# Transformer block: causal self-attention, cross-attention, top-two mixture of experts

A Trainium2 kernel in raw Bass, and a series of changes to it. Each change is traced through the code, then its result is given.

The first block runs self-attention and then cross-attention as 64 steps, one per head pair and group of four token tiles; each engine has its own instruction stream. The tensor engine leaves scores, values and output sums in the four PSUM tensors `psS`, `psT`, `psA` and `psW`, and the scalar and vector engines move them out, splitting operands into high and low parts for `product`. The second block runs 16 token units (the matmuls of the first one are issued in the first block) and 16 shared-expert units listed in `UNITS`, scatters hidden rows by indirect DMA into `hs`, pushes 39 slot tiles through `w2s`, and gathers the results back from `ys`. Semaphores order everything: counts such as `ab_mm`, `h_done`, `h_lo`, `proj_mm` and `shared_added` rise by one per finished instruction or group, and each reader waits for the count that covers its data.

## The inputs

The reference program's inputs, by name, type and shape:

~~~text
x: float32 [16, 128, 256]
ctx_1024: float32 [16, 128, 256]
L0_attn_Wq: float32 [256, 1024]
L0_attn_Wk: float32 [256, 1024]
L0_attn_Wv: float32 [256, 1024]
L0_attn_Wr: float32 [1024, 256]
L0_xattn_w_q: float32 [256, 1024]
L0_xattn_w_k: float32 [256, 1024]
L0_xattn_w_v: float32 [256, 1024]
L0_xattn_w_o: float32 [1024, 256]
L0_ffn_w_in: float32 [1024, 256]
L0_ffn_w_out: float32 [256, 512]
L0_ffn_w1: float32 [1024, 256]
L0_ffn_w2: float32 [8, 256, 512]
L0_ffn_wg: float32 [2, 256]
L0_ffn_we: float32 [8, 256]
L0_ffn_gb: float32 [2]
L0_ffn_eb: float32 [8]
~~~

## The kernel

This version passes the check below. Parts that the changes do not touch are left out, as marked.

~~~python
from contextlib import ExitStack
import concourse.bass as bass
from concourse import mybir
F32 = mybir.dt.float32
F32R = mybir.dt.float32r
ACT = mybir.ActivationFunctionType
ALU = mybir.AluOpType
AX = mybir.AxisListType
P = 128
B, S, D = 16, 128, 256
HEADS, HD = 16, 64
INNER = HEADS * HD
HID = 512
GROUPS, PER_GROUP = 2, 4
NE = GROUPS * PER_GROUP
NG = GROUPS + NE
TOP_K = 2
EPS = 1e-5
MASK = -50.0
SCALE = HD ** -0.5
LARGE = 3e38
TPG = 4
GT = TPG * P
NGRP = B // TPG
KT = D // P
PAIRS = HEADS // 2
HT = HID // P
CHUNK = KT * INNER
WARM = 13
STAGES = 3
CHOICES = TOP_K
NT = (CHOICES * B * S + NE * (P - 1)) // P
SLOTS = NT * P
LOADS = 6
YGS = 12
BIG = 65536.0
BUFS = 3
HSLOTS = 12
def build(nc, x, ctxT, wq, wk, wv, wr, xq, xk, xv, xr, w1, win, wout, w2, wgate, bgate, out):
    ctx = ExitStack()
    with ctx:
        def sem(name):
            return ctx.enter_context(nc.semaphore(name))
        def sb(name, shape, dt=F32, stack=ctx):
            return stack.enter_context(nc.sbuf_tensor(name, shape, dt))
        def ps(name):
            return ctx.enter_context(nc.psum_tensor(name, [P, 2, 512], F32))
# ... lines 48 to 97 left out
        hs = nc.dram_tensor("hs", [SLOTS, HID], F32, kind="Internal").ap()
        ys = nc.dram_tensor("ys", [SLOTS, D], F32, kind="Internal").ap()
        w2_raw = nc.dram_tensor("w2_raw", [HT, P, NE * D], F32, kind="Internal").ap()
        def flat(ap):
            return ap.rearrange("p a b -> p (a b)")
        def rows(g):
            return xres[:, bass.ds(g * TPG, TPG), :]
        def row_tile(g, t):
            return flat(xres[:, bass.ds(g * TPG + t, 1), :])
        def product(o, lhs, rhs, start, stop, **kw):
# ... lines 108 to 110 left out
            return nc.tensor.matmul(o, ll, rh, start=False, stop=stop, **kw)
        def ln_stats(dve, g, row_g, loaded=()):
            for t in range(TPG):
                if loaded:
                    dve.wait_ge(loaded[t], 16)
                nc.vector.bn_stats(bnst[:, t, :], row_tile(row_g, t)).then_inc(bn_done, 1)
            dve.wait_ge(bn_done, (g + 1) * TPG)
            dve.sem_inc(bn_seen, 1)
            for t in range(TPG):
                nc.vector.bn_aggr(mv[:, t, :], bnst[:, t, :]).then_inc(mv_done, 1)
# ... lines 121 to 144 left out
        def z_transposes(pe, g, banks):
            pe.wait_ge(z_done, (g + 1) * TPG)
            for k in range(KT):
                for t in range(TPG):
                    mm = nc.tensor.transpose(banks[:, k, t * P:(t + 1) * P], z[:, t, k * P:(k + 1) * P], ident[:])
                mm.then_inc(zT_mm, 1)
        def z_split_hi(act, g, banks, hi=None):
            hi = zhi if hi is None else hi
            for k in range(KT):
                act.wait_ge(zT_mm, g * KT + k + 1)
                nc.scalar.activation(hi[:, k, :], banks[:, k, :], ACT.Copy).then_inc(z_hi, 1)
        def z_split_lo(dve, g, banks, split=None):
            hi, lo = split or (zhi, zlo)
            for k in range(KT):
# ... lines 159 to 161 left out
        def residual(dve, G, sub):
            dve.wait_ge(proj_mm, (G + 1) * PAIRS)
            for i in range(2):
                half = flat(xres[:, bass.ds((G - sub * NGRP) * TPG + 2 * i, 2), :])
                r = nc.vector.tensor_tensor(half, psA[:, i, :], half, ALU.add)
            r.then_inc(res_done, 1)
        L0 = 2 * NGRP
        ORDER = (1, 2, 0, 3)
        def gate_logits(pe, n, z_g, bank):
            pe.wait_ge(z_lo, (n + L0 + 1) * KT)
            for k in range(KT):
                mm = product(psW[0:NG, bank, :], (gws[0][:, k, :], gws[1][:, k, :]), (z_g[0][:, k, :], z_g[1][:, k, :]),
# ... lines 174 to 192 left out
        PIECES = [f"{w} {half}" for w, half in
# ... lines 194 to 198 left out
        BY_POOL = ("wk upper", "wr lower", "wr upper", "xv upper", "xr lower", "xk upper", "xr upper",
                   "w1 lower")
        def wait_lo(eng, name):
            before = PIECES[:PIECES.index(name) + 1]
            by_pool = sum(n in BY_POOL for n in before)
            if name in BY_POOL:
                eng.wait_ge(w_lo_pool, by_pool)
            else:
                eng.wait_ge(w_lo, len(before) - by_pool)
        def piece(n, shape):
            return stage[:, n % STAGES, 0:shape[1] * shape[2]].rearrange("p (a b) -> p a b", a=shape[1])
        def load(sp, n, src):
            if n >= STAGES:
                wait_lo(sp, PIECES[n - STAGES])
            sp.dma_start(piece(n, src.shape), src).then_inc(stage_in[n % STAGES], 16)
# ... lines 214 to 240 left out
        H_AT = (6, 7, 8, 9, 10, 11, 0, 1, 2, 3, 4, 5)
# ... lines 242 to 244 left out
        with att:
# ... lines 246 to 263 left out
            Q, K, V = 0, 1, 2
            HC, HP = INNER // 2, PAIRS // 2
# ... lines 266 to 273 left out
            N_SELF = len(pieces)
# ... lines 275 to 277 left out
            N_ATT = len(pieces)
# ... lines 279 to 281 left out
            SWAPS = {(0, 0): ("wq upper", "wr lower"), (0, 1): ("wk upper",), (0, 2): ("wr upper",),
                     (NGRP - 1, 3): ("xq lower",), (NGRP - 1, 4): ("xk lower",), (NGRP - 1, 5): ("xv lower",),
                     (NGRP - 1, 7): ("xv upper",), (NGRP, 0): ("xr lower", "xq upper"), (NGRP, 1): ("xk upper",),
                     (NGRP, 2): ("xr upper",), (2 * NGRP - 1, 3): ("w1 lower",), (2 * NGRP - 1, 5): ("w1 upper",)}
            assert len(pieces) == PIECES.index("wout")
            STEPS = 2 * NGRP * PAIRS
            PEEL = 3
            LN_AT = PEEL
            GATE_AT = (2 * NGRP - 1, 4)
            N_CONST = 4
            head_rows = [slice(h * HD, (h + 1) * HD) for h in range(2)]
            def swaps(G, j):
                return [(PIECES.index(n), n in BY_POOL) for n in SWAPS.get((G, j), ())] if isinstance(G, int) else []
            block = att.enter_context(nc.Block())
            @block.sync
            def _(sp):
                xv_ = x.rearrange("(g t p) d -> g p t d", p=P, t=TPG)
                for t in range(TPG):
                    sp.dma_start(xres[:, t, :], xv_[0][:, t, :]).then_inc(x_first[t], 16)
                for n in range(STAGES):
                    load(sp, n, pieces[n][0])
                ctx_v = ctxT.rearrange("(k p) t -> p k t", p=P)
                sp.dma_start(graw[:], k_rows(wgate)).then_inc(gate_in, 16)
                sp.dma_start(gbias[:], bgate).then_inc(gate_in, 16)
                for n in range(STAGES, 2 * STAGES):
                    load(sp, n, pieces[n][0])
                for g in range(1, NGRP):
                    sp.dma_start(xres[:, g * TPG:(g + 1) * TPG, :], xv_[g]).then_inc(x_in[g - 1], 16)
                for n in range(2 * STAGES, N_SELF):
                    load(sp, n, pieces[n][0])
                sp.wait_ge(zeroed, 3)
                sp.dma_start(hs.rearrange("(t p) d -> p t d", p=P),
                             above[:].unsqueeze(1).broadcast_to([P, NT, HID])).then_inc(slots_zero, 16)
                sp.dma_start(w2_raw, w2.rearrange("(k p) n -> k p n", p=P)).then_inc(w2_copied, 16)
                sp.dma_start(craw, ctx_v[:, :, 0:GT]).then_inc(ctx_in, 16)
                for n in range(N_SELF, N_ATT):
                    load(sp, n, pieces[n][0])
                for g in range(1, NGRP):
                    sp.wait_ge(c_lo, g)
                    sp.dma_start(craw, ctx_v[:, :, g * GT:(g + 1) * GT]).then_inc(ctx_in, 16)
                sp.wait_ge(c_lo, NGRP)
                for n in range(N_ATT, len(pieces)):
                    load(sp, n, pieces[n][0])
                load(sp, len(pieces), late_sources[0])
                sp.wait_ge(slots_zero, 16)
            @block.gpsimd
            def _(pool):
# ... lines 329 to 338 left out
                pool.wait_ge(consts, N_CONST)
                def step(G, j, after):
                    s = G * PAIRS + j
                    for i in range(2):
# ... lines 343 to 381 left out
                for j in range(PEEL, PAIRS):
                    step(2 * NGRP - 1, j, 2)
                    if j == LN_AT + 1:
                        nc.gpsimd.memset(earlier[:], 1.0).then_inc(ffn_ones, 1)
                        nc.gpsimd.memset(before[:].bitcast(F32), 1.0).then_inc(ffn_ones, 1)
                        nc.gpsimd.memset(ones[:].bitcast(F32), 1.0).then_inc(ffn_ones, 1)
                    if j == LN_AT + 2:
                        pool.wait_ge(ffn_ones, 3)
                        nc.gpsimd.affine_select(out=earlier[:], in_=earlier[:], compare_op=ALU.is_gt, fill=0.0, base=0,
                                                pattern=[[1, NE], [-1, NE]], channel_multiplier=0).then_inc(ffn_consts, 1)
                        nc.gpsimd.affine_select(out=before[:], in_=before[:].bitcast(F32), compare_op=ALU.is_gt, fill=0.0,
                                                base=0, pattern=[[1, P]], channel_multiplier=-1).then_inc(ffn_consts, 1)
                nc.gpsimd.iota(thresholds[:], pattern=[[P, B]], base=0, channel_multiplier=0,
                               allow_small_or_imprecise_dtypes=True).then_inc(ffn_consts, 1)
                nc.gpsimd.iota(slot_ids[:], pattern=[[1, NT]], base=0, channel_multiplier=0,
                               allow_small_or_imprecise_dtypes=True).then_inc(ffn_consts, 1)
            @block.scalar
            def _(act):
                act.preload_act_table(ACT.Exp)
                def split_context(cg):
                    act.wait_ge(ctx_in, (cg + 1) * 16)
                    nc.scalar.activation(flat(chi[:]), flat(craw), ACT.Copy).then_inc(c_hi, 1)
                def q_copy(G, j):
                    act.wait_ge(qk_mm, 2 * (G * PAIRS + j) + 1)
                    nc.scalar.activation(q[:], psW[:, Q, :], ACT.Copy).then_inc(q_copied, 1)
                def v_copy(G, half, t, bank):
                    act.wait_ge(v_mm, G * 2 * TPG + half * TPG + t + 1)
                    nc.scalar.activation(v[:, t, half * HC:(half + 1) * HC], psW[:, bank, :], ACT.Copy).then_inc(v_copied, 1)
                def pT_copy(s):
                    act.wait_ge(pT_mm, 2 * s - 1)
                    nc.scalar.activation(pT[:, 0, :], psT[:, 0, :], ACT.Copy).then_inc(pT0_copied, 1)
                def oT_split(s, parity):
                    act.wait_ge(oT_mm, s)
                    nc.scalar.activation(flat(oT[0][:, parity, :, :]), psT[:, 1, :], ACT.Copy).then_inc(oT_hi, 1)
                def step(G, j, after, depth=2):
                    s = G * PAIRS + j
                    if depth > 1:
# ... lines 419 to 421 left out
                    for i in range(2):
# ... lines 423 to 428 left out
                        e.then_inc(exp_done, 1)
                        if i == 0 and (j + 1 < PAIRS or after < 2):
                            q_copy(G, j + 1)
                        elif i == 0:
                            gate_bias(act, 0, q, 0)
                            gate_bias(act, 1, kt, 1)
                    if j == PAIRS - 2 and after == 1:
                        act.wait_ge(qk_mm, 2 * (s + 2))
                        split_context(G + 1 - NGRP)
# ... lines 438 to 492 left out
            def _(dve):
                def k_copy(G, j):
                    dve.wait_ge(qk_mm, 2 * (G * PAIRS + j) + 2)
                    nc.vector.tensor_copy(kt[:], psW[:, K, :]).then_inc(k_copied, 1)
                def pT_copy(s):
                    dve.wait_ge(pT_mm, 2 * s)
                    nc.vector.tensor_copy(pT[:, 1, :], psT[:, 1, :]).then_inc(pT1_copied, 1)
# ... lines 500 to 503 left out
                def step(G, j, after, causal=True, depth=2, sub=0):
                    s = G * PAIRS + j
                    row_g = G + 1 - after * NGRP
                    for i in range(2):
                        if i and depth > 1:
# ... lines 509 to 511 left out
                        if causal:
                            dve.sem_inc(s_seen, 1)
                            for n in range(TPG):
                                sc = psS[:, i, n * P:(n + 1) * P]
                                m = nc.vector.tensor_tensor_reduce(sc, sc, mask[:], 1.0, LARGE, ALU.add, ALU.min,
                                                                   nmin[:, i * TPG + n:i * TPG + n + 1])
                        else:
                            m = nc.vector.tensor_reduce(nmin[:, r], psS[:, i, :].rearrange("p (n k) -> p n k", k=P),
                                                        AX.X, ALU.min)
                        m.then_inc(min_done, 1)
                    if after == 2 and j >= LN_AT:
                        n = {LN_AT: 0, LN_AT + 1: 1, PAIRS - 2: 2, PAIRS - 1: 3}.get(j, 0)
                        if j > LN_AT and n:
                            ln_rows(dve, L0 + n - 1, ORDER[n - 1])
                        if j == LN_AT or 0 < n < 3:
                            dve.wait_ge(res_done, NGRP + ORDER[n] + 2)
                            ln_stats(dve, L0 + n, ORDER[n])
                    elif j == LN_AT:
                        if after:
                            dve.wait_ge(res_done, (G + 2 - NGRP if isinstance(G, int) else NGRP) + 1)
                        ln_stats(dve, G + 1, row_g)
                    for i in range(2):
                        dve.wait_ge(exp_done, 2 * s + i + 1)
                        r = slice(i * TPG, (i + 1) * TPG)
                        nc.vector.reciprocal(rsum[:, r], psums[:, r]).then_inc(recip_done, 1)
                        if i == 0 and (j + 1 < PAIRS or after < 2):
                            k_copy(G, j + 1)
                        if i == 0 and depth > 0:
                            pT_copy(s)
                    if j == 1 and not (isinstance(G, int) and G == 0):
                        residual(dve, G - 1, sub)
                    if after < 2 and j == PAIRS - 2:
                        z_split_lo(dve, G + 1, psW)
                    if after == 2 and j >= PAIRS - 3:
                        n = j - (PAIRS - 3)
                        z_split_lo(dve, L0 + n, psW, z_of[ORDER[n]])
                    for n, by_pool in swaps(G, j):
                        _, hi, lo, scale = pieces[n]
                        if not by_pool:
                            weights_lo(dve, n, lo, hi, scale)
                    if isinstance(G, int) and (G, j) == GATE_AT:
                        dve.wait_ge(g_hi, 1)
                        nc.vector.tensor_tensor(gws[1][:], graw[:], gws[0][:].bitcast(F32),
                                                ALU.subtract).then_inc(g_lo, 1)
                def first_lo(n):
                    weights_lo(dve, n, pieces[n][2], pieces[n][1], pieces[n][3])
                dve.sem_inc(res_done, 1)
                ln_stats(dve, 0, 0, x_first)
                ln_rows(dve, 0, 0)
                first_lo(Q)
# ... lines 562 to 591 left out
            def _(pe):
# ... lines 593 to 595 left out
                def qk_project(sub, G, j):
                    jj = j % PAIRS
                    sources = [(zhi, zlo), (chi, clo) if sub == 1 else (zhi, zlo)]
                    if jj == 0:
                        g = G + j // PAIRS
                    half = "lower" if jj < HP else "upper"
                    if jj % HP == 0:
                        wait_lo(pe, f"{'wx'[sub]}q {half}")
                    if j == 1:
                        pe.wait_ge(v_copied, G * 2 * TPG + TPG)
                    elif 3 <= j <= TPG + 2:
                        pe.wait_ge(v_copied, G * 2 * TPG + TPG + j - 2)
                    for n, (hi, lo) in enumerate(sources):
                        if n == K and jj % HP == 0:
                            wait_lo(pe, f"{'wx'[sub]}k {half}")
                            if sub == 1 and jj == 0:
                                pe.wait_ge(c_lo, g + 1 - NGRP)
                        for k in range(KT):
                            if n == Q and jj == 0:
                                pe.wait_ge(z_lo, g * KT + k + 1)
                            c = slice(jj * P, (jj + 1) * P)
                            mm = product(psW[:, n, :], (wh[n][:, k, c], wl[n][:, k, c]), (hi[:, k, :], lo[:, k, :]),
                                         k == 0, k == KT - 1)
                        mm.then_inc(qk_mm, 1)
# ... lines 620 to 627 left out
                def v_first_half(sub, G):
                    wait_lo(pe, f"{'wx'[sub]}v lower")
                    for t in range(TPG):
                        if t < 2:
                            pe.wait_ge((q_copied, k_copied)[t], G * PAIRS + 1)
                        else:
                            pe.wait_ge(v_copied, G * 2 * TPG + t - 1)
                        v_project(sub, 0, t, t % 2)
# ... lines 636 to 654 left out
                def weighted_values(s, j):
                    pe.wait_ge(pT0_copied, s)
                    pe.wait_ge(pT1_copied, s)
                    for b in range(TPG):
                        keys = slice(b * P, (b + 1) * P)
                        for h, r in enumerate(head_rows):
                            c = slice(j * P + h * HD, j * P + (h + 1) * HD)
                            mm = nc.tensor.matmul(psT[r, 1, keys], v[:, b, c], pT[:, h, keys], start=True, stop=True,
                                                  skip_group_check=True)
                    mm.then_inc(oT_mm, 1)
                def out_project(j, parity):
                    for t in range(TPG):
                        mm = product(psA[:, t // 2, (t % 2) * D:(t % 2 + 1) * D], tuple(o[:, parity, t, :] for o in oT),
                                     (wo_hi[:, j, :], wo_lo[:, j, :]), j == 0 and t % 2 == 0, j == PAIRS - 1,
                                     skip_group_check=True)
                    mm.then_inc(proj_mm, 1)
                def step(sub, G, j, after, depth=2):
# ... lines 672 to 675 left out
                    if j + 1 < PAIRS:
                        if after == 2 and j == PAIRS - 2:
                            pe.wait_ge(z_lo, (L0 + 1) * KT)
                        qk_project(sub, G, j + 1)
                    elif after < 2:
                        qk_project(after, G, j + 1)
                    else:
                        pe.wait_ge(gate_in, 32)
                        pe.wait_ge(g_lo, 1)
                        pe.wait_ge(z_lo, (L0 + 2) * KT)
                        for n in range(2):
                            gate_logits(pe, n, z_of[ORDER[n]], n)
                    if depth > 0:
                        p_transposes(s, 1, first=depth == 1)
                    if depth > 1:
                        if j == 2:
                            pe.wait_ge(res_done, G + 1)
                            wait_lo(pe, f"{'wx'[sub]}r lower")
                        if j == HP + 2:
                            wait_lo(pe, f"{'wx'[sub]}r upper")
                        out_project((j - 2) % PAIRS, j % 2)
                    if 1 <= j <= TPG:
                        pe.wait_ge(q_copied, s + 2)
                        if j == 1:
                            wait_lo(pe, f"{'wx'[sub]}v upper")
                        v_project(sub, 1, j - 1, 0)
                    if j == PAIRS - 2 or after == 2 and j == PAIRS - 3:
                        pe.wait_ge(q_copied, s + 2)
                        pe.wait_ge(k_copied, s + 2)
                    if after < 2 and j == PAIRS - 2:
                        z_transposes(pe, G + 1, psW)
                    if after == 2 and j >= PAIRS - 3:
                        if j == PAIRS - 1:
                            pe.wait_ge(gate_biased, 2)
                        z_transposes(pe, L0 + j - (PAIRS - 3), psW)
                    if j == PAIRS - 1 and after < 2:
                        v_first_half(after, G + 1)
                    if depth > 0:
                        if j == 1:
                            pe.wait_ge(v_copied, G * 2 * TPG + TPG)
                        if j == HP + 1:
                            pe.wait_ge(v_copied, G * 2 * TPG + 2 * TPG)
                        weighted_values(s, (j - 1) % PAIRS)
                z_transposes(pe, 0, psW)
                qk_project(0, 0, 0)
                v_first_half(0, 0)
                for j in range(PEEL):
                    step(0, 0, j, 0, depth=j)
                with pe.Fori(0, NGRP - 1) as G:
                    for j in range(PEEL, PAIRS):
                        step(0, G, j, 0)
                    for j in range(PEEL):
                        step(0, G + 1, j, 0)
# ... lines 729 to 740 left out
                p_transposes(STEPS, 1)
                out_project(PAIRS - 2, 0)
                gate_logits(pe, 2, z_of[ORDER[2]], 0)
                gate_transposes(pe, 0, q)
                gate_transposes(pe, 1, kt)
# ... lines 746 to 748 left out
                for k in range(KT):
                    token_half(psS, z_of[ORDER[0]], 0, 0, k)
                weighted_values(STEPS, PAIRS - 1)
                for k in range(KT):
                    mm = token_half(psS, z_of[ORDER[0]], 0, 1, k)
                mm.then_inc(ab_mm, 1)
                pe.wait_ge(oT_lo, STEPS)
# ... lines 756 to 758 left out
        with ffn:
# ... lines 760 to 791 left out
            low, high, match1, match2 = scratch(above, 0), scratch(above, 1), scratch(ties, 0), scratch(ties, 1)
            full = above[:, 2 * B * NE:3 * B * NE].rearrange("p (e t) -> p e t", t=B)
            before_e = above[:, 3 * B * NE:3 * B * NE + NE * NE].rearrange("p (a b) -> p a b", a=NE)
            passed = logitsT[0:1, 0:NT * NE].rearrange("p (i e) -> p i e", e=NE)
            H_ORDER = [g * TPG + t for g in ORDER for t in range(TPG)]
            S_ORDER = (3, 0, 1, 2)
            AHEAD = B - 2
            OUT_ORDER = [g * TPG + t for g in S_ORDER for t in range(TPG)]
            def h_slot(T):
                n = H_ORDER.index(T)
                if n < HSLOTS:
                    return chunk(H_AT[n])
                if n < HSLOTS + 2:
                    return flat(z[:, 2 * (n - HSLOTS):2 * (n - HSLOTS) + 2, :])
                return (above, ties)[n - HSLOTS - 2][:]
            slots_ps = psW[:, 0, 0:(B + 1) * NE].rearrange("p (t e) -> p t e", e=NE)
            ABS = [psS, psT]
            T_BANKS = [psS[:, 0, :], psS[:, 1, :], psW[:, 0, :]]
            Y_BANKS = [psT[:, 0, 0:D], psT[:, 1, 0:D], psW[:, 1, 0:D]]
            def hT(n, i):
                b = i % BUFS
                return w1s[n][:, b // 2, (b % 2) * HID:(b % 2 + 1) * HID].rearrange("p (k t) -> p k t", k=HT)
            def hl(i):
                return chunk(i % LOADS)
            def y_rows(i):
                return z[:, i % BUFS, :]
            def yg(n):
                return chunk(LOADS + n % YGS // 2)[:, (n % 2) * D:(n % 2 + 1) * D]
            GSTEPS = 19
            N0 = PIECES.index("wout")
            late = [(late_sources[0], wouts[0][:], wouts[1][:])]
            W2_PARTS = [(k, slice(c * INNER, (c + 1) * INNER)) for k in range(HT) for c in range(2)]
            ROUND = (range(0, 3 * TPG), range(3 * TPG, B))
            UNITS = [f"H{T}" for T in H_ORDER] + [f"S{g}{m}" for g in S_ORDER for m in range(HT)]
            BEHIND = UNITS.index("S00")
            S_UNITS = [n for n in UNITS if n[0] == "S"]
            def s_before(u):
                return sum(n[0] == "S" for n in UNITS[:u])
            block2 = ffn.enter_context(nc.Block())
            @block2.sync
            def _(sp):
                sp.wait_ge(w2_copied, 16)
                for k in range(HT):
                    sp.dma_start(w2s[1][:, k, :].bitcast(F32), w2_raw[k]).then_inc(w2_in[k], 16)
                sp.wait_ge(scattered, B * CHOICES * 16)
                def load_slots(i):
                    if i >= LOADS:
                        sp.wait_ge(hT_mm, i - LOADS + 1)
                    sp.dma_start(hl(i), hs[i * P:(i + 1) * P, :]).then_inc(hl_in[i % LOADS], 16)
                for i in range(LOADS):
                    load_slots(i)
                for i in range(NT):
                    if i + LOADS < NT:
                        load_slots(i + LOADS)
                    sp.wait_ge(y_copied, i + 1)
                    sp.dma_start(ys[i * P:(i + 1) * P, :], y_rows(i)).then_inc(y_out[i % BUFS], 16)
                for i, T in enumerate(OUT_ORDER):
                    if T // TPG == S_ORDER[-1]:
                        sp.wait_ge(shared_added, 2 * NGRP)
                    sp.wait_ge(added, CHOICES * (i + 1))
                    sp.dma_start(out[T * P:(T + 1) * P, :], xres[:, T, :]).then_inc(stored, 16)
                sp.wait_ge(stored, 16 * B)
            @block2.gpsimd
            def _(pool):
                ln_scale(pool, L0 + 3)
                pool.wait_ge(slots_zero, 16)
                pool.wait_ge(slots_known, 1)
                for u, T in enumerate(H_ORDER):
                    pool.wait_ge(h_done, u + 1)
                    for c in range(CHOICES):
                        d = nc.gpsimd.indirect_dma_start(
                            hs[:, :], bass.IndirectOffsetOnAxis(ap=slot[:, c, T:T + 1], axis=0), h_slot(T), None,
                            bounds_check=SLOTS - 1, oob_is_err=False)
                        d.then_inc(scattered, 16)
                for b in range(BUFS):
                    pool.wait_ge(y_out[b], (NT // BUFS) * 16)
                for n in range(B * CHOICES):
                    if n >= YGS:
                        pool.wait_ge(added, n - YGS + 1)
                    T, c = OUT_ORDER[n // CHOICES], n % CHOICES
                    nc.gpsimd.indirect_dma_start(
                        yg(n), None, ys[:, :], bass.IndirectOffsetOnAxis(ap=slot[:, c, T:T + 1], axis=0),
                        bounds_check=SLOTS - 1, oob_is_err=False).then_inc(yg_in[n % YGS], 16)
            @block2.scalar
            def _(act):
                def unit(u):
                    act.wait_ge(ab_mm, u + 1)
                    if u >= 2:
                        if UNITS[u - 2][0] == "S":
                            act.wait_ge(h_lo, s_before(u - 1))
                        else:
                            act.wait_ge(h_done, u - 1)
                    nc.scalar.activation(silu[:, u % 2, :], ABS[u % 2][:, 0, :], ACT.Silu).then_inc(silu_done, 1)
                def split(name):
                    u, g, m = UNITS.index(name), int(name[1]), int(name[2])
                    act.wait_ge(h_done, u + 1)
                    if S_ORDER.index(g):
                        act.wait_ge(shared_mm, S_ORDER.index(g))
                    nc.scalar.activation(hids[0][:, m, :], silu[:, u % 2, :], ACT.Copy).then_inc(h_hi, 1)
                def w2_hi_part(i):
                    k, c = W2_PARTS[i]
                    act.wait_ge(w2_in[k], 16)
                    nc.scalar.activation(w2s[0][:, k, c], w2s[1][:, k, c].bitcast(F32), ACT.Copy).then_inc(w2_hi, 1)
# ... lines 895 to 901 left out
                unit(2)
                z_split_hi(act, 3 + L0, psW, zs[3][0])
                act.preload_act_table(ACT.Exp)
                exps(0)
# ... lines 906 to 910 left out
                unit(5)
                unit(6)
                weights_hi(act, N0, late[0][1])
                unit(7)
                for u in range(8, 16):
                    unit(u)
                    if u < 14:
                        w2_hi_part(u - 8)
                unit(UNITS.index("S30"))
                for m in range(HT - 1):
                    unit(UNITS.index(f"S3{m}") + 1)
                    split(f"S3{m}")
                split("S33")
                w2_hi_part(6)
                w2_hi_part(7)
                def expert_hi(i):
                    act.wait_ge(hT_mm, i + 1)
                    if i >= BUFS:
                        act.wait_ge(y_mm, i - BUFS + 1)
                    nc.scalar.activation(flat(hT(0, i)), T_BANKS[i % BUFS], ACT.Copy).then_inc(hT_hi, 1)
                def copy_rows(i):
                    act.wait_ge(y_mm, i + 1)
                    if i >= BUFS:
                        act.wait_ge(y_out[i % BUFS], 16 * (i // BUFS))
# ... lines 935 to 937 left out
                for i in range(NT):
                    if i + 2 < NT:
                        expert_hi(i + 2)
                    copy_rows(i)
                unit(BEHIND)
                for u in range(BEHIND + 1, len(UNITS)):
                    unit(u)
                    split(UNITS[u - 1])
                split(UNITS[-1])
            @block2.vector
            def _(dve):
# ... lines 949 to 1025 left out
                def unit(u):
                    name = UNITS[u]
                    dve.wait_ge(silu_done, u + 1)
                    if name[0] == "H":
                        T = int(name[1:])
                        if u >= HSLOTS + 2:
                            dve.wait_ge(weights_known, 2)
                        elif u < HSLOTS and H_AT[u] in (4, 5):
                            wait_lo(dve, "wout")
                        dst = h_slot(T)
                    else:
                        dst = silu[:, u % 2, :]
                    nc.vector.tensor_tensor(dst, ABS[u % 2][:, 1, :], silu[:, u % 2, :], ALU.mult).then_inc(h_done, 1)
                def split(name):
                    u, m = UNITS.index(name), int(name[2])
                    dve.wait_ge(h_hi, S_UNITS.index(name) + 1)
                    nc.vector.tensor_tensor(hids[1][:, m, :], silu[:, u % 2, :], hids[0][:, m, :].bitcast(F32),
                                            ALU.subtract).then_inc(h_lo, 1)
                def w2_lo_part(i):
                    k, c = W2_PARTS[i]
                    dve.wait_ge(w2_hi, i + 1)
                    nc.vector.tensor_tensor(w2s[1][:, k, c], w2s[1][:, k, c].bitcast(F32), w2s[0][:, k, c].bitcast(F32),
                                            ALU.subtract).then_inc(w2_lo, 1)
# ... lines 1049 to 1074 left out
                def slot_experts():
# ... lines 1076 to 1082 left out
                    linked()
                    nc.vector.tensor_copy(offsets[:], expert_of[:]).then_inc(experts_known, 1)
                def slot_weights():
                    link, linked = chain(slot_step, 13)
# ... lines 1087 to 1092 left out
                    for c, match in enumerate((match1, match2)):
                        nc.vector.tensor_reduce(weight[:, c, :], match, AX.X, ALU.add).then_inc(weights_known, 1)
                def add_shared(g):
                    n = S_ORDER.index(g)
                    dve.wait_ge(shared_mm, n + 1)
                    if n == NGRP - 1:
                        dve.wait_ge(added, AHEAD * CHOICES)
                    for i in range(2):
                        half = flat(xres[:, g * TPG + 2 * i:g * TPG + 2 * i + 2, :])
                        nc.vector.tensor_tensor(half, psA[:, i, :], half, ALU.add).then_inc(shared_added, 1)
                def add_routed(i):
                    T = OUT_ORDER[i]
                    if i < B - TPG or i >= AHEAD:
                        dve.wait_ge(shared_added, 2 * (i // TPG + 1))
                    for c in range(CHOICES):
                        n = i * CHOICES + c
                        dve.wait_ge(yg_in[n % YGS], 16 * (n // YGS + 1))
                        if c:
                            dve.wait_ge(added, n)
                        nc.vector.scalar_tensor_tensor(xres[:, T, :], yg(n), weight[:, c, T:T + 1], xres[:, T, :],
                                                       ALU.mult, ALU.add).then_inc(added, 1)
                residual(dve, L0 - 1, 1)
                dve.wait_ge(res_done, L0 + 1)
                ln_stats(dve, 3 + L0, 3)
                unit(0)
                logits_copy(0)
                ln_rows(dve, 3 + L0, 3)
                unit(1)
                unit(2)
                z_split_lo(dve, 3 + L0, psW, zs[3])
                dve.wait_ge(gate_copied, 1)
                dve.wait_ge(ffn_consts, 4)
# ... lines 1125 to 1135 left out
                slot_experts()
                unit(7)
                slot_weights()
                weights_lo(dve, N0, late[0][2], late[0][1])
                for u in range(8, 16):
                    unit(u)
                    if 9 <= u < 15:
                        w2_lo_part(u - 9)
                unit(UNITS.index("S30"))
                for m in range(HT - 1):
                    unit(UNITS.index(f"S3{m}") + 1)
                    split(f"S3{m}")
                split("S33")
                w2_lo_part(6)
                w2_lo_part(7)
                add_shared(3)
                for i in range(NT):
                    dve.wait_ge(hT_hi, i + 1)
                    nc.vector.tensor_tensor(flat(hT(1, i)), T_BANKS[i % BUFS], flat(hT(0, i)).bitcast(F32),
                                            ALU.subtract).then_inc(hT_lo, 1)
                dve.wait_ge(weights_known, 2)
                unit(BEHIND)
                routed = iter(range(B))
                for name, n in (("S01", 0), ("S02", 1), ("S03", 1), ("S10", 1), ("S11", 1), ("S12", 1), ("S13", 1), ("S20", 1), ("S21", 2), ("S22", 1),
                                ("S23", 1)):
                    u = UNITS.index(name)
                    unit(u)
                    split(UNITS[u - 1])
                    for _ in range(n):
                        add_routed(next(routed))
                    if name in ("S10", "S20"):
                        add_shared(int(name[1]) - 1)
                split(UNITS[-1])
                for i in routed:
                    if i == AHEAD:
                        add_shared(2)
                    add_routed(i)
            @block2.tensor
            def _(pe):
                def unit(name):
                    u = UNITS.index(name)
                    pair = ABS[u % 2]
                    if u == 1:
                        pe.wait_ge(oT_lo, STEPS)
                    if u >= 2:
                        pe.wait_ge(h_done, u - 1)
                    if u >= BEHIND:
                        pe.wait_ge(y_copied, NT)
                    if name[0] == "H":
                        T = int(name[1:])
                        for half in range(2):
                            for k in range(KT):
                                mm = token_half(pair, zs[T // TPG], T % TPG, half, k)
                    else:
                        g, m = int(name[1]), int(name[2])
                        if m == 0:
                            wait_lo(pe, "win")
                        for half in range(2):
                            c = slice(half * HID + m * P, half * HID + (m + 1) * P)
                            for k in range(KT):
                                mm = product(pair[:, half, :], (wins[0][:, k, c], wins[1][:, k, c]),
                                             (zs[g][0][:, k, :], zs[g][1][:, k, :]), k == 0, k == KT - 1)
                    mm.then_inc(ab_mm, 1)
                def shared_out(g):
                    n = S_ORDER.index(g)
                    wait_lo(pe, "wout")
                    if n:
                        pe.wait_ge(shared_added, 2 * n)
                    else:
                        pe.wait_ge(res_done, L0 + 1)
                    for k in range(HT):
                        pe.wait_ge(h_lo, n * HT + k + 1)
                        for t in range(TPG):
                            r = slice(t * P, (t + 1) * P)
                            mm = product(psA[:, t // 2, (t % 2) * D:(t % 2 + 1) * D], (hids[0][:, k, r], hids[1][:, k, r]),
                                         (wouts[0][:, k, :], wouts[1][:, k, :]), k == 0 and t % 2 == 0, k == HT - 1,
                                         skip_group_check=True)
                    mm.then_inc(shared_mm, 1)
                def slot_counts():
# ... lines 1215 to 1217 left out
                    for t in range(B):
                        mm = nc.tensor.matmul(slots_ps[:, t + 1:B + 1, :], ones[:],
                                              sel[:, t, :].unsqueeze(1).broadcast_to([P, B - t, NE]), start=False,
                                              stop=t == B - 1, skip_group_check=True)
                    mm.then_inc(slot_mm, 1)
                unit("H5")
                unit("H6")
                pe.wait_ge(gate_copied, 1)
                z_transposes(pe, L0 + 3, psW)
                unit("H7")
                gate_logits(pe, 3, zs[3], 0)
                unit("H8")
                gate_transposes(pe, 3, logitsT)
                unit("H9")
                unit("H10")
                pe.wait_ge(ffn_consts, 4)
                slot_counts()
                for T in H_ORDER[H_ORDER.index(10) + 1:]:
                    unit(f"H{T}")
                for m in range(HT):
                    unit(f"S3{m}")
                shared_out(3)
                def turn(i):
                    pe.wait_ge(hl_in[i % LOADS], 16 * (i // LOADS + 1))
                    if i >= BUFS:
                        pe.wait_ge(hT_lo, i - BUFS + 1)
                    for k in range(HT):
                        tr = nc.tensor.transpose(T_BANKS[i % BUFS][:, k * P:(k + 1) * P], hl(i)[:, k * P:(k + 1) * P], ident[:])
                    tr.then_inc(hT_mm, 1)
                def expert(i):
                    offset = pe.value_load(offsets[0:1, i:i + 1], min_val=0, max_val=(NE - 1) * D)
                    pe.wait_ge(hT_lo, i + 1)
                    if i >= BUFS:
                        pe.wait_ge(y_copied, i - BUFS + 1)
                    for k in range(HT):
                        mm = product(Y_BANKS[i % BUFS], (hT(0, i)[:, k, :], hT(1, i)[:, k, :]),
                                     tuple(w[:, k, bass.ds(offset, D)] for w in w2s), k == 0, k == HT - 1)
                    mm.then_inc(y_mm, 1)
                pe.wait_ge(h_done, BEHIND)
                pe.wait_ge(experts_known, 1)
                pe.wait_ge(w2_lo, len(W2_PARTS))
                turn(0)
                turn(1)
                for i in range(NT):
                    if i + 2 < NT:
                        turn(i + 2)
                    expert(i)
                for name in UNITS[BEHIND:]:
                    unit(name)
                    if name == "S10":
                        shared_out(0)
                    if name == "S20":
                        shared_out(1)
                shared_out(2)
def kernel(**inputs):
    import numpy as _np
# ... lines 1274 to 1276 left out
    def c(a):
        return _np.ascontiguousarray(a)
# ... lines 1279 to 1293 left out
    args = [nc.dram_tensor(n, v.shape, _mybir.dt.from_np(v.dtype), kind="ExternalInput").ap() for n, v in arrays.items()]
    out = nc.dram_tensor("out", (tokens, d), _mybir.dt.float32, kind="ExternalOutput").ap()
# ... lines 1296 to 1299 left out
~~~

## The check

Each version is built for the chip and then run in the instruction-level simulator with its race detector on. The run must end, and the outputs must be finite and agree with the reference within bounds. A version can fail by a data race (a PSUM bank conflict among them), a semaphore race, a deadlock, NaN or inf, wrong values, a read of memory that it has not written, or a refusal by the build. The simulator fills memory that was never written with NaN and refuses most reads of bytes that still belong to an earlier tile.

## Change 1, to the kernel above

~~~diff
--- before.py
+++ after.py
@@ -296,7 +296,7 @@
             @block.sync
             def _(sp):
                 xv_ = x.rearrange("(g t p) d -> g p t d", p=P, t=TPG)
-                for t in range(TPG):
+                for t in range(0, TPG, 2):
                     sp.dma_start(xres[:, t, :], xv_[0][:, t, :]).then_inc(x_first[t], 16)
                 for n in range(STAGES):
                     load(sp, n, pieces[n][0])
@@ -397,6 +397,9 @@
                                allow_small_or_imprecise_dtypes=True).then_inc(ffn_consts, 1)
             @block.scalar
             def _(act):
+                xv_ = x.rearrange("(g t p) d -> g p t d", p=P, t=TPG)
+                for t in range(1, TPG, 2):
+                    act.dma_start(xres[:, t, :], xv_[0][:, t, :]).then_inc(x_first[t], 16)
                 act.preload_act_table(ACT.Exp)
                 def split_context(cg):
                     act.wait_ge(ctx_in, (cg + 1) * 16)
@@ -523,7 +526,7 @@
                         n = {LN_AT: 0, LN_AT + 1: 1, PAIRS - 2: 2, PAIRS - 1: 3}.get(j, 0)
                         if j > LN_AT and n:
                             ln_rows(dve, L0 + n - 1, ORDER[n - 1])
-                        if j == LN_AT or 0 < n < 3:
+                        if j == LN_AT:
                             dve.wait_ge(res_done, NGRP + ORDER[n] + 2)
                             ln_stats(dve, L0 + n, ORDER[n])
                     elif j == LN_AT:
@@ -538,6 +541,10 @@
                             k_copy(G, j + 1)
                         if i == 0 and depth > 0:
                             pT_copy(s)
+                    if after == 2 and j in (LN_AT + 1, PAIRS - 2):
+                        n = 1 if j == LN_AT + 1 else 2
+                        dve.wait_ge(res_done, NGRP + ORDER[n] + 2)
+                        ln_stats(dve, L0 + n, ORDER[n])
                     if j == 1 and not (isinstance(G, int) and G == 0):
                         residual(dve, G - 1, sub)
                     if after < 2 and j == PAIRS - 2:
@@ -823,7 +830,7 @@
             W2_PARTS = [(k, slice(c * INNER, (c + 1) * INNER)) for k in range(HT) for c in range(2)]
             ROUND = (range(0, 3 * TPG), range(3 * TPG, B))
             UNITS = [f"H{T}" for T in H_ORDER] + [f"S{g}{m}" for g in S_ORDER for m in range(HT)]
-            BEHIND = UNITS.index("S00")
+            BEHIND = UNITS.index("S10")
             S_UNITS = [n for n in UNITS if n[0] == "S"]
             def s_before(u):
                 return sum(n[0] == "S" for n in UNITS[:u])
@@ -917,12 +924,13 @@
                     if u < 14:
                         w2_hi_part(u - 8)
                 unit(UNITS.index("S30"))
-                for m in range(HT - 1):
-                    unit(UNITS.index(f"S3{m}") + 1)
-                    split(f"S3{m}")
-                split("S33")
-                w2_hi_part(6)
-                w2_hi_part(7)
+                for u in range(UNITS.index("S30") + 1, BEHIND):
+                    unit(u)
+                    split(UNITS[u - 1])
+                    if UNITS[u - 1] == "S33":
+                        w2_hi_part(6)
+                        w2_hi_part(7)
+                split(UNITS[BEHIND - 1])
                 def expert_hi(i):
                     act.wait_ge(hT_mm, i + 1)
                     if i >= BUFS:
@@ -1142,13 +1150,15 @@
                     if 9 <= u < 15:
                         w2_lo_part(u - 9)
                 unit(UNITS.index("S30"))
-                for m in range(HT - 1):
-                    unit(UNITS.index(f"S3{m}") + 1)
-                    split(f"S3{m}")
-                split("S33")
-                w2_lo_part(6)
-                w2_lo_part(7)
-                add_shared(3)
+                for u in range(UNITS.index("S30") + 1, BEHIND):
+                    unit(u)
+                    if UNITS[u] == "S01":
+                        add_shared(3)
+                    split(UNITS[u - 1])
+                    if UNITS[u - 1] == "S33":
+                        w2_lo_part(6)
+                        w2_lo_part(7)
+                split(UNITS[BEHIND - 1])
                 for i in range(NT):
                     dve.wait_ge(hT_hi, i + 1)
                     nc.vector.tensor_tensor(flat(hT(1, i)), T_BANKS[i % BUFS], flat(hT(0, i)).bitcast(F32),
@@ -1156,15 +1166,15 @@
                 dve.wait_ge(weights_known, 2)
                 unit(BEHIND)
                 routed = iter(range(B))
-                for name, n in (("S01", 0), ("S02", 1), ("S03", 1), ("S10", 1), ("S11", 1), ("S12", 1), ("S13", 1), ("S20", 1), ("S21", 2), ("S22", 1),
-                                ("S23", 1)):
+                add_shared(0)
+                for name, n in (("S11", 2), ("S12", 1), ("S13", 1), ("S20", 2), ("S21", 2), ("S22", 1), ("S23", 1)):
                     u = UNITS.index(name)
                     unit(u)
                     split(UNITS[u - 1])
                     for _ in range(n):
                         add_routed(next(routed))
-                    if name in ("S10", "S20"):
-                        add_shared(int(name[1]) - 1)
+                    if name == "S20":
+                        add_shared(1)
                 split(UNITS[-1])
                 for i in routed:
                     if i == AHEAD:
@@ -1236,7 +1246,10 @@
                     unit(f"H{T}")
                 for m in range(HT):
                     unit(f"S3{m}")
+                unit("S00")
                 shared_out(3)
+                for m in range(1, HT):
+                    unit(f"S0{m}")
                 def turn(i):
                     pe.wait_ge(hl_in[i % LOADS], 16 * (i // LOADS + 1))
                     if i >= BUFS:
@@ -1244,8 +1257,9 @@
                     for k in range(HT):
                         tr = nc.tensor.transpose(T_BANKS[i % BUFS][:, k * P:(k + 1) * P], hl(i)[:, k * P:(k + 1) * P], ident[:])
                     tr.then_inc(hT_mm, 1)
-                def expert(i):
-                    offset = pe.value_load(offsets[0:1, i:i + 1], min_val=0, max_val=(NE - 1) * D)
+                def offset_of(i):
+                    return pe.value_load(offsets[0:1, i:i + 1], min_val=0, max_val=(NE - 1) * D)
+                def expert(i, offset):
                     pe.wait_ge(hT_lo, i + 1)
                     if i >= BUFS:
                         pe.wait_ge(y_copied, i - BUFS + 1)
@@ -1259,9 +1273,10 @@
                 turn(0)
                 turn(1)
                 for i in range(NT):
+                    offset = offset_of(i)
                     if i + 2 < NT:
                         turn(i + 2)
-                    expert(i)
+                    expert(i, offset)
                 for name in UNITS[BEHIND:]:
                     unit(name)
                     if name == "S10":
~~~

Half of the first `x` tiles load from the scalar queue, two `ln_stats` calls move later, the `S0` units precede the expert loop, and offsets load before `turn`. Two things are to be checked: whether `hids` and `psA` are rewritten only after `shared_out(3)` and `add_shared(3)` with no cyclic wait, and whether each `add_routed` finds its `shared_added` count already raised by earlier vector instructions.

`UNITS` holds S30–S33 at 16–19, S00 at 20 and S10 at 24. `shared_out(3)` waits for `h_lo` 4, raised by the vector split of S33, which now follows vector `unit(20)`. That unit needs `ab_mm` 21, and the tensor engine issues `unit("S00")` ahead of `shared_out(3)`, so the wait does not close on itself. The scalar split of S00 waits for `shared_mm` 1 before writing `hids[0]`, and its vector half waits for `h_hi` 5. `psA` restarts in `shared_out(0)`, behind `shared_added` 2 from `add_shared(3)` in vector trip 21. Units 20–23 finish ahead of the loop, so `h_done` reaches 24.

On the vector engine `add_shared(3)` gives `shared_added` 2, and `add_shared(0)` after `unit(BEHIND)` gives 4; `shared_out(0)` needs `h_lo` 8 and `shared_added` 2, both reached before the loop. Tiles 0–5 follow, needing 2 or 4. `add_shared(1)` at S20 gives 6; tiles 6–11 need 4 or 6. Tiles 12 and 13 skip the wait. `add_shared(2)` finds `added` 28 and gives 8 for tiles 14 and 15.

The scalar queue loads x tiles 1 and 3 first, so all four `x_first` reach 16. The moved `ln_stats` calls wait for `res_done` 8 and 6, raised by `residual` on the same engine at `j == 1` of this group or earlier, and each still stands before the `ln_rows` of its rows. Each offset still loads behind `experts_known` 1, and no other `value_load` stands between it and its products.

Verdict: it passes the check.

Result: the version passed the check.

## Change 2, on top of change 1

~~~diff
--- before.py
+++ after.py
@@ -700,7 +700,8 @@
                             wait_lo(pe, f"{'wx'[sub]}r lower")
                         if j == HP + 2:
                             wait_lo(pe, f"{'wx'[sub]}r upper")
-                        out_project((j - 2) % PAIRS, j % 2)
+                        if after < 2 or j < PAIRS - 1:
+                            out_project((j - 2) % PAIRS, j % 2)
                     if 1 <= j <= TPG:
                         pe.wait_ge(q_copied, s + 2)
                         if j == 1:
@@ -723,6 +724,8 @@
                         if j == HP + 1:
                             pe.wait_ge(v_copied, G * 2 * TPG + 2 * TPG)
                         weighted_values(s, (j - 1) % PAIRS)
+                    if after == 2 and j == PAIRS - 1:
+                        out_project(j - 2, j % 2)
                 z_transposes(pe, 0, psW)
                 qk_project(0, 0, 0)
                 v_first_half(0, 0)
~~~

In the last attention step, the tensor engine now issues `out_project` for pair `PAIRS - 3` after `weighted_values` instead of before it. Two things are to be checked: whether the parity of `oT` that `out_project` reads stays untouched by the `oT_split` that `weighted_values` releases, and whether `psA` and `proj_mm` still receive every pair in order before the last `residual`.

At `j` = 7 with `after == 2`, s is 63, and the moved call is `out_project(5, 1)`: it reads `oT` at parity 1. The `weighted_values(s, (j - 1) % PAIRS)` now ahead of it computes pair 6 and raises `oT_mm` to 63. Pair 6 belongs to parity 0, as `out_project(PAIRS - 2, 0)` shows by reading it there. Parity 1 is written again for pair 7, after `oT_mm` 64 from `weighted_values(STEPS, PAIRS - 1)`, later in the tensor stream. The Trainium skill's TensorE page says matmuls complete in program order, so count 64 means the reads of pair 5 are over.

The guard drops one call exactly where the new line adds one, with the same pair and parity, so `proj_mm` gains the same count. Pair 4 was summed at `j` = 6 and pair 6 follows the last step, so the order 4, 5, 6 stands. Only pair 0 passes a start flag, and the instructions now in front write `psW` and `psT`. `residual(dve, L0 - 1, 1)` waits for `proj_mm` 64, and `shared_out(3)` reuses `psA` behind `res_done` 9.

Verdict: it passes the check.

Result: the version passed the check.

## Change 3, to the kernel above

~~~diff
--- before.py
+++ after.py
@@ -1244,8 +1244,9 @@
                     for k in range(HT):
                         tr = nc.tensor.transpose(T_BANKS[i % BUFS][:, k * P:(k + 1) * P], hl(i)[:, k * P:(k + 1) * P], ident[:])
                     tr.then_inc(hT_mm, 1)
-                def expert(i):
-                    offset = pe.value_load(offsets[0:1, i:i + 1], min_val=0, max_val=(NE - 1) * D)
+                def offset_of(i):
+                    return pe.value_load(offsets[0:1, i:i + 1], min_val=0, max_val=(NE - 1) * D)
+                def expert(i, offset):
                     pe.wait_ge(hT_lo, i + 1)
                     if i >= BUFS:
                         pe.wait_ge(y_copied, i - BUFS + 1)
@@ -1259,9 +1260,10 @@
                 turn(0)
                 turn(1)
                 for i in range(NT):
+                    offset = offset_of(i)
                     if i + 2 < NT:
                         turn(i + 2)
-                    expert(i)
+                    expert(i, offset)
                 for name in UNITS[BEHIND:]:
                     unit(name)
                     if name == "S10":
~~~

Each tile's expert offset is now loaded by `offset_of` before `turn(i + 2)` and passed to `expert` as an argument. Two things are to be checked: whether the value from `value_load` stays intact across `turn(i + 2)` until the products slice `w2s` with it, and whether `offsets` is completely written, behind `experts_known`, before the first `offset_of`.

`offset_of(i)` loads `offsets[0:1, i:i + 1]` on the tensor engine and returns the value. Between it and the products stands `turn(i + 2)`, which contains semaphore waits with constant counts and four transposes with constant slices of `T_BANKS` and `hl`; it holds no `value_load`. `offset_of(i + 1)` belongs to the next trip, behind the products of `expert(i, offset)` in the same stream. So one offset is live at a time, and `bass.ds(offset, D)` uses the value of tile i. With at most 1792 + 256 = 2048 columns, every slice lies inside `w2s`, which is final behind `pe.wait_ge(w2_lo, len(W2_PARTS))`, a count of 8.

The vector engine writes `offsets` in one `tensor_copy(offsets[:], expert_of[:])` with `then_inc(experts_known, 1)`. The Trainium skill's PSUM page states that an increment attached to an engine instruction fires on its completion. `pe.wait_ge(experts_known, 1)` stands before `turn(0)`, hence before all 39 loads. `slot_experts()` comes before vector `unit(7)`, so it needs no result of the expert loop. The waits for `hT_lo` and `y_copied` keep their places in front of the products.

Verdict: it passes the check.

Result: the version passed the check.

## Change 4, to the kernel above

~~~diff
--- before.py
+++ after.py
@@ -693,7 +693,8 @@
                             wait_lo(pe, f"{'wx'[sub]}r lower")
                         if j == HP + 2:
                             wait_lo(pe, f"{'wx'[sub]}r upper")
-                        out_project((j - 2) % PAIRS, j % 2)
+                        if after < 2 or j < PAIRS - 1:
+                            out_project((j - 2) % PAIRS, j % 2)
                     if 1 <= j <= TPG:
                         pe.wait_ge(q_copied, s + 2)
                         if j == 1:
@@ -716,6 +717,8 @@
                         if j == HP + 1:
                             pe.wait_ge(v_copied, G * 2 * TPG + 2 * TPG)
                         weighted_values(s, (j - 1) % PAIRS)
+                    if after == 2 and j == PAIRS - 1:
+                        out_project(j - 2, j % 2)
                 z_transposes(pe, 0, psW)
                 qk_project(0, 0, 0)
                 v_first_half(0, 0)
~~~

The tensor engine's `out_project` in the final attention step moves from before `z_transposes` to after `weighted_values`. Two things are to be checked: whether `psA` accumulates all pairs and `proj_mm` reaches its full count before `residual(dve, L0 - 1, 1)` reads, and whether `oT` at parity `j % 2` holds pair `j - 2` complete and unreplaced at the new place.

For `after == 2` and `j` = 7 the guard skips the old call, and the new line issues the same one, `out_project(5, 1)`. The calls stay one per pair, so `proj_mm` still reaches the 64 that `residual(dve, L0 - 1, 1)` waits for. In `psA` pair 5 lands after pair 4 from `j` = 6 and before `out_project(PAIRS - 2, 0)`. Its start flag needs `j == 0`, so it only adds. The instructions it now follows write `psW` and `psT`; the Trainium skill's PSUM page limits a start flag's clearing to the written bank, so the sums in `psA` survive. Those instructions wait for `gate_biased` 2, for `z_done` 44 and for `pT0_copied` and `pT1_copied` 63, none of which needs the sum of pair 5.

Every wait in front of the old place is still in front of the new one, so pair 5 is complete in parity 1. `weighted_values(63, 6)` releases the split of pair 6, which `out_project(PAIRS - 2, 0)` reads from parity 0. Pair 7 takes parity 1 only behind `oT_mm` 64, raised by a matmul issued after `out_project(5, 1)`; by the TensorE page matmuls complete in program order, so the reads have ended.

Verdict: it passes the check.

Result: the version passed the check.
